# A change to a kernel

A Trainium2 kernel in raw Bass for eight cores. Each change is traced through the code before it is run; then its result is given, and at the end why.

## The inputs

From the reference program:

~~~python
kernel_name = 'mk_seq_postln_d1_jaxref_1024_aa1f2e'
def setup_inputs(seed: int = 0):
    np.random.seed(seed)
    _w = jnp.asarray
    def _L0_attn_setup():
        import jax, jax.numpy as jnp
        import numpy as np
        B, T, D = (8, 2048, 1024)
        K_SIZE = 1024
        key = jax.random.key(seed)
        ks = jax.random.split(key, 4)
        s = 0.02
        return {'minibatch': jax.random.normal(ks[0], (B, T, D), dtype=jnp.float32), 'Wq': jax.random.normal(ks[1], (D, K_SIZE), dtype=jnp.float32) * s, 'bq': jnp.zeros((K_SIZE,), dtype=jnp.float32), 'Wk': jax.random.normal(ks[2], (D, K_SIZE), dtype=jnp.float32) * s, 'bk': jnp.zeros((K_SIZE,), dtype=jnp.float32), 'Wv': jax.random.normal(ks[3], (D, D), dtype=jnp.float32) * s, 'bv': jnp.zeros((D,), dtype=jnp.float32)}
    _L0_attn_in = _L0_attn_setup()
    def _L0_ffn_setup():
        import jax, jax.numpy as jnp
        import numpy as np
        D_MODEL = 1024
        M = 64
        INNER = 16
        key = jax.random.key(seed)
        ks = jax.random.split(key, 9)
        def init(k, shape, fan_in):
            bound = 1.0 / np.sqrt(fan_in)
            return jax.random.uniform(k, shape, jnp.float32, -bound, bound)
        x = jax.random.normal(ks[0], (16, 4096, D_MODEL), dtype=jnp.float32)
        Win = init(ks[1], (D_MODEL, M), D_MODEL)
        bin_ = init(ks[2], (M,), D_MODEL)
        W1 = init(ks[3], (M, INNER), 1)
        b1 = init(ks[4], (M, INNER), 1)
        W2 = init(ks[5], (M, INNER), INNER)
        b2 = init(ks[6], (M,), INNER)
        Wout = init(ks[7], (M, D_MODEL), M)
        bout = init(ks[8], (D_MODEL,), M)
        return {'x': x, 'Win': Win, 'bin_': bin_, 'W1': W1, 'b1': b1, 'W2': W2, 'b2': b2, 'Wout': Wout, 'bout': bout}
    _L0_ffn_in = _L0_ffn_setup()
    _d = {
        "L0_attn_minibatch": _L0_attn_in["minibatch"],
        "L0_attn_Wq": _L0_attn_in["Wq"],
        "L0_attn_bq": _L0_attn_in["bq"],
        "L0_attn_Wk": _L0_attn_in["Wk"],
        "L0_attn_bk": _L0_attn_in["bk"],
        "L0_attn_Wv": _L0_attn_in["Wv"],
        "L0_attn_bv": _L0_attn_in["bv"],
        "L0_ffn_Win": _L0_ffn_in["Win"],
        "L0_ffn_bin_": _L0_ffn_in["bin_"],
        "L0_ffn_W1": _L0_ffn_in["W1"],
        "L0_ffn_b1": _L0_ffn_in["b1"],
        "L0_ffn_W2": _L0_ffn_in["W2"],
        "L0_ffn_b2": _L0_ffn_in["b2"],
        "L0_ffn_Wout": _L0_ffn_in["Wout"],
        "L0_ffn_bout": _L0_ffn_in["bout"],
    }
    _x0 = _d["L0_attn_minibatch"]
    _d["L0_attn_minibatch"] = jax.random.normal(jax.random.fold_in(jax.random.key(seed), 1), (8, 2048, 1024), dtype=_x0.dtype)
    del _x0
    return _d
~~~

## The kernel

This version passes the check below. Parts that the changes do not touch are left out, as marked.

~~~python
import numpy as np
import concourse.bass as bass
import concourse.mybir as mybir
from concourse.bass_utils import run_bass_kernel_spmd
from contextlib import ExitStack
F32 = mybir.dt.float32
BF16 = mybir.dt.bfloat16
AF = mybir.ActivationFunctionType
ALU = mybir.AluOpType
AX = mybir.AxisListType
T, D = 2048, 1024
NT, NDC = 16, 8
M, INNER = 64, 16
NXS = 8
VS = D + M
CW = [T - 128 * jc for jc in range(NT)]
COFF = [sum(CW[:jc]) for jc in range(NT)]
PTOT = sum(CW)
NCH = [2 if w > 1024 else 1 for w in CW]
CH0 = [sum(NCH[:jc]) for jc in range(NT)]
LATE = 12
NRA = 5
BANK6, BANK7 = 6 * 512, 7 * 512
def chunk(jc, c):
    return COFF[jc] + 1024 * c, min(1024, CW[jc] - 1024 * c)
# ... lines 26 to 47 left out
SLOT = big_slots()
BASE = [0, 1024, 2048]
def build_nc(debug=False):
    nc = bass.Bass("TRN2", target_bir_lowering=False)
    def din(name, shape):
        return nc.dram_tensor(name, shape, F32, kind="ExternalInput").ap()
    x_h = din("x", [T, D])
    xt_h = din("xt", [4, NDC, 128, 512])
    wqT_h = din("wqT", [D, D])
    wkT_h = din("wkT", [D, D])
    wv_h = din("wv", [D, D])
    wvT_h = din("wvT", [D, D])
    bq_h = din("bqT", [128, 8])
    bk_h = din("bkT", [128, 8])
    bv_h = din("bvT", [128, 8])
    bvr_h = din("bvr", [1, D])
    win_h = din("win", [D, M])
    bin_h = din("bin2", [128, 1])
    w1c_h = din("w1c", [128, 8])
    b1c_h = din("b1c", [128, 8])
    w2d_h = din("w2d", [128, 8 * M])
    b2c_h = din("b2c", [M, 1])
    wout_h = din("wout", [M, D])
    boutr_h = din("boutr", [1, D])
    mask_h = din("mask", [128, 128])
    ident_h = din("ident", [128, 128])
    z_h = nc.dram_tensor("z", [T, D], F32, kind="ExternalOutput").ap()
    left, right, sems = ExitStack(), ExitStack(), ExitStack()
    def sbl(name, shape, dtype):
        return left.enter_context(nc.sbuf_tensor(name + "_sb", shape, dtype, side="left"))
    def sem(name):
        return sems.enter_context(nc.semaphore(name))
    ps = left.enter_context(nc.psum_tensor("ps", [128, 4096], F32))
    xT = sbl("xT", [128, NDC * T], BF16)
    Kp = sbl("Kp", [128, NDC * T], BF16)
    V = sbl("V", [128, NT * VS], BF16)
    P = sbl("P", [128, PTOT], BF16)
    B = sbl("B", [128, NDC * D], BF16)
    bvb = sbl("bvb", [128, D], BF16)
    mask = sbl("mask", [128, 128], BF16)
    ident = sbl("ident", [128, 128], BF16)
    onesm = sbl("onesm", [128, 128], BF16)
    winc = sbl("winc", [128, NDC * M], BF16)
    winc2 = sbl("winc2", [128, NDC * M], BF16)
    WU = sbl("WU", [128, NDC * 65], BF16)
    w2d = sbl("w2d", [128, 8 * M], BF16)
# ... lines 94 to 96 left out
    b1x = sbl("b1x", [128, 8], F32)
    bin2 = sbl("bin2", [128, 1], F32)
    b2c = sbl("b2c", [M, 1], F32)
    b2x = sbl("b2x", [M, 1], F32)
    nb1 = sbl("nb1", [128, 8], F32)
    b1h = sbl("b1h", [128, 8], BF16)
    bq = sbl("bq", [128, 8], BF16)
    bk = sbl("bk", [128, 8], BF16)
    bv = sbl("bv", [128, 8], BF16)
    bvw = sbl("bvw", [128, M], F32)
    w_s = sbl("w_s", [128, 8], F32)
    qk_s = sbl("qk_s", [128, 1], F32)
    c_s = sbl("c_s", [128, 16], F32)
    eps = sbl("eps", [128, 1], F32)
    nm0 = sbl("nm0", [128, 16], F32)
# ... lines 112 to 127 left out
    wv = r1.enter_context(nc.sbuf_tensor("wv_sb", [128, NDC * D], BF16, side="right"))
    wkT = r1.enter_context(nc.sbuf_tensor("wkT_sb", [128, NDC * D], BF16, side="right"))
    wqT = r1.enter_context(nc.sbuf_tensor("wqT_sb", [128, NDC * D], BF16, side="right"))
    wvf = Kp[:, :].bitcast(F32)
    x0f = P[:, 0:8192].bitcast(F32)
    wvT = P[:, 8192:16384]
    bvrep = P[:, 16384:17408]
    bkrep = Kp[:, 0:D]
    winf = B[:, 0:2 * NDC * M].bitcast(F32)
    bvrf = B[M:M + 1, 2048:4096].bitcast(F32)
    bvrh = B[M:M + 1, 4096:5120]
    sWv = [sem(f"sWv{k}") for k in range(8)]
    sX0 = [sem(f"sX0_{k}") for k in range(8)]
    sX1 = [sem(f"sX1_{k}") for k in range(4)]
    sX2, sX3, sBv, sWvT = sem("sX2"), sem("sX3"), sem("sBv"), sem("sWvT")
    sWk = [sem(f"sWk{k}") for k in range(8)]
    sWq = [sem(f"sWq{k}") for k in range(8)]
    sCst, sFfn, sFb, sWin, sZst = sem("sCst"), sem("sFfn"), sem("sFb"), sem("sWin"), sem("sZst")
    sXs = [sem(f"sXs{k}") for k in range(NXS)]
    pV, pCs, pB, pW, pU, pK, pVw = (sem("pV"), sem("pCs"), sem("pB"), sem("pW"), sem("pU"),
                                    sem("pK"), sem("pVw"))
    pS, pSp, pR, pT, pG, pO = sem("pS"), sem("pSp"), sem("pR"), sem("pT"), sem("pG"), sem("pO")
    vX0, vV, vRep, vWc, vWu, vU, vVw, vSet, vOne = (
        sem("vX0"), sem("vV"), sem("vRep"), sem("vWc"), sem("vWu"), sem("vU"), sem("vVw"),
        sem("vSet"), sem("vOne"))
    vB1, vH, pB2 = sem("vB1"), sem("vH"), sem("pB2")
    vMax, vMin, vEb, vSum, vRc, vR0, vSc = (sem("vMax"), sem("vMin"), sem("vEb"), sem("vSum"),
                                            sem("vRc"), sem("vR0"), sem("vSc"))
    vY, vNm, vS, vG, vZp, vNm2, vZ = (sem("vY"), sem("vNm"), sem("vS"), sem("vG"), sem("vZp"),
                                      sem("vNm2"), sem("vZ"))
    aWv, aB, aK, aEx, aF0, aSq, aLn, aRs, aH, aSq2, aLn2, aRs2 = (
        sem("aWv"), sem("aB"), sem("aK"), sem("aEx"), sem("aF0"), sem("aSq"), sem("aLn"),
        sem("aRs"), sem("aH"), sem("aSq2"), sem("aLn2"), sem("aRs2"))
    pRh, pOh, vBn, vMv = sem("pRh"), sem("pOh"), sem("vBn"), sem("vMv")
    vRh, vZh = sem("vRh"), sem("vZh")
    vBr, pBv, aBv = sem("vBr"), sem("pBv"), sem("aBv")
    emptied = {}
    def pair(k):
        return ps[:, k * 1024:(k + 1) * 1024]
    csum = ps[:, BANK6:BANK6 + 64]
    bvwp = ps[:, BANK6 + 64:BANK6 + 128]
    wp, up, qkp = BANK6 + 128, BANK6 + 136, BANK6 + 144
    VWP = (1024, 1024 + 512, BANK6 + 256)
    BP = (3, 2, 0, 1, 2, 0, 1, 2)
    KP = (0, 1, 2, 0)
    VWT = ((0, 7), (7, 7), (14, 2))
    with nc.Block() as block:
        xT3 = xT[:, :].rearrange("p (c t) -> p c t", c=NDC)
        xt4 = xt_h.rearrange("b c p t -> b p c t")
        V3 = V[:, :].rearrange("p (t v) -> p t v", t=NT)
        WU3 = WU[:, :].rearrange("p (c m) -> p c m", c=NDC)
        @block.gpsimd
        def _(g):
            g.wait_ge(sX0[5], 16)
            for k in range(4):
                g.dma_start(out=xT3[:, 2 * k:2 * k + 2, 512:1024],
                            in_=xt4[1, :, 2 * k:2 * k + 2, :]).then_inc(sX1[k], 16)
            g.dma_start(out=xT3[:, :, 1024:1536], in_=xt4[2, :, :, :]).then_inc(sX2, 16)
            g.dma_start(out=xT3[:, :, 1536:2048], in_=xt4[3, :, :, :]).then_inc(sX3, 16)
            g.dma_start(out=bq[:, :], in_=bq_h).then_inc(sCst, 16)
            g.dma_start(out=bk[:, :], in_=bk_h).then_inc(sCst, 16)
            g.dma_start(out=bv[:, :], in_=bv_h).then_inc(sCst, 16)
            for kc in range(NDC):
                g.dma_start(out=wkT[:, kc * D:(kc + 1) * D],
                            in_=wkT_h[kc * 128:(kc + 1) * 128, :]).then_inc(sWk[kc], 16)
                g.dma_start(out=wqT[:, kc * D:(kc + 1) * D],
                            in_=wqT_h[kc * 128:(kc + 1) * 128, :]).then_inc(sWq[kc], 16)
            g.dma_start(out=wvT.rearrange("p (c o) -> p c o", c=NDC),
                        in_=wvT_h.rearrange("(c p) o -> p c o", p=128)).then_inc(sWvT, 16)
            g.dma_start(out=mask[:, :], in_=mask_h).then_inc(sFfn, 16)
            g.dma_start(out=ident[:, :], in_=ident_h).then_inc(sFfn, 16)
            g.dma_start(out=w2d[:, :], in_=w2d_h).then_inc(sFfn, 16)
            g.dma_start(out=wout[0:M, :], in_=wout_h).then_inc(sFfn, 16)
            g.dma_start(out=wout[M:M + 1, :], in_=boutr_h).then_inc(sFfn, 16)
        @block.tensor
        def _(t):
            def vmm(tt, vt, kc, k):
                return t.matmul(ps[:, k * 1024 + vt * 512:k * 1024 + vt * 512 + 512],
                                xT[:, kc * T + tt * 128:kc * T + tt * 128 + 128],
                                wv[:, kc * D + vt * 512:kc * D + vt * 512 + 512],
                                start=(kc == 0), stop=(kc == 7))
            t.wait_ge(vSet, 2)
            t.wait_ge(vBr, 1)
            for vt in range(2):
                ins = t.matmul(ps[:, 3 * 1024 + vt * 512:3 * 1024 + vt * 512 + 512],
                               gTs[M:M + 1, 0:128], bvrh[:, vt * 512:(vt + 1) * 512],
                               start=True, stop=True)
            ins.then_inc(pBv, 1)
            for kc in range(6):
                t.wait_ge(vX0, kc + 1)
                t.wait_ge(aWv, kc + 1)
                for tt in range(4):
                    if kc == 0 and tt == 3:
                        t.wait_ge(aBv, 1)
                    for vt in range(2):
                        vmm(tt, vt, kc, tt)
            t.wait_ge(vX0, 8)
            t.wait_ge(aWv, 8)
            for tt in range(4):
                for vt in range(2):
                    for kc in (6, 7):
                        ins = vmm(tt, vt, kc, tt)
                ins.then_inc(pV, 1)
            for h in range(2):
                for kc in range(NDC):
                    if h == 0 and kc % 2 == 0:
                        t.wait_ge(sX1[kc // 2], 16)
                    for tt in (4 + 2 * h, 5 + 2 * h):
                        if kc == 0:
                            t.wait_ge(vV, tt - 4 + 1)
                        for vt in range(2):
                            ins = vmm(tt, vt, kc, tt - 4)
                        if kc == 7:
                            ins.then_inc(pV, 1)
            for tt in range(8, 16):
                if tt == 8:
                    t.wait_ge(sX2, 16)
                if tt == 12:
                    t.wait_ge(sX3, 16)
                k = (tt - 8) % 3
                t.wait_ge(vV, 4 + k + 1 if tt < 11 else tt - 3 + 1)
                for vt in range(2):
                    for kc in range(NDC):
                        ins = vmm(tt, vt, kc, k)
                ins.then_inc(pV, 1)
                if tt == 13:
                    t.wait_ge(vV, 8)
                    t.wait_ge(vOne, 2)
                    t.wait_ge(sWin, 16)
                    for kc in range(NDC):
                        ins = t.matmul(csum, onesm[:, :], winc2[:, kc * M:(kc + 1) * M],
                                       start=(kc == 0), stop=(kc == 7))
                    ins.then_inc(pCs, 1)
            t.wait_ge(sCst, 48)
            def bmm(dc, h, kc):
                o = BP[dc] * 1024 + h * 512
                return t.matmul(ps[:, o:o + 512],
                                wkT[:, kc * D + dc * 128:kc * D + dc * 128 + 128],
                                wqT[:, kc * D + h * 512:kc * D + h * 512 + 512],
                                start=(kc == 0), stop=(kc == 7))
            t.wait_ge(vWc, 1)
            for kc in range(6):
                t.wait_ge(sWk[kc], 16)
                t.wait_ge(sWq[kc], 16)
                for dc in range(4):
                    if kc == 0 and dc >= 1:
                        t.wait_ge(vV, 13 + dc)
                    for h in range(2):
                        bmm(dc, h, kc)
            t.wait_ge(sWk[6], 16)
            t.wait_ge(sWq[6], 16)
            t.wait_ge(sWk[7], 16)
            t.wait_ge(sWq[7], 16)
            for dc in range(4):
                for h in range(2):
                    for kc in (6, 7):
                        ins = bmm(dc, h, kc)
                ins.then_inc(pB, 1)
            for dc in range(4, NDC):
                t.wait_ge(aB, (2, 3, 4, 5)[dc - 4])
                for h in range(2):
                    for kc in range(NDC):
                        ins = bmm(dc, h, kc)
                ins.then_inc(pB, 1)
                for d2 in (2 * dc - 8, 2 * dc - 7):
                    for kc in range(NDC):
                        t.matmul(ps[:, wp + d2:wp + d2 + 1],
                                 wqT[:, kc * D + d2 * 128:kc * D + d2 * 128 + 128],
                                 bk[:, kc:kc + 1], start=(kc == 0), stop=(kc == 7))
                    for kc in range(NDC):
                        t.matmul(ps[:, up + d2:up + d2 + 1],
                                 wkT[:, kc * D + d2 * 128:kc * D + d2 * 128 + 128],
                                 bq[:, kc:kc + 1], start=(kc == 0), stop=(kc == 7))
            t.wait_ge(vRep, 2)
            for kc in range(NDC):
                t.matmul(ps[:, qkp:qkp + 1], bkrep[:, kc * 128:(kc + 1) * 128],
                         bq[:, kc:kc + 1], start=(kc == 0), stop=(kc == 7))
            t.wait_ge(vWc, 2)
            for kc in range(NDC):
                ins = t.matmul(bvwp, bvrep[:, kc * 128:(kc + 1) * 128],
                               winc[:, kc * M:(kc + 1) * M], start=(kc == 0), stop=(kc == 7))
            ins.then_inc(pW, 1)
            t.wait_ge(sWvT, 16)
            for dc in range(NDC):
                for kc in range(NDC):
# ... lines 313 to 316 left out
            for u in range(4):
                k = KP[u]
                if u == 0:
                    t.wait_ge(aB, 8)
                if u == 3:
                    t.wait_ge(aK, 2)
# ... lines 323 to 347 left out
        def _(v):
            v.memset(onesm[:, :], -1.0 / D).then_inc(vOne, 1)
            v.memset(eps[:, :], 1e-5).then_inc(vSet, 1)
            v.memset(gTs[M:M + 1, :], 1.0).then_inc(vSet, 1)
            v.wait_ge(sBv, 16)
            v.tensor_copy(bvrh, bvrf).then_inc(vBr, 1)
            for kc in range(NDC):
                v.wait_ge(sX0[kc], 16)
                v.tensor_copy(xT3[:, kc, 0:512], x0f[:, kc * 512:(kc + 1) * 512]).then_inc(vX0, 1)
            v.wait_ge(aBv, 1)
            def vevac(tt, k):
                v.wait_ge(pV, tt + 1)
                v.tensor_tensor(V3[:, tt, 0:D], pair(k), bvb[:, :], ALU.add).then_inc(vV, 1)
            for tt in range(8):
                vevac(tt, tt % 4)
            for tt in range(8, 16):
                vevac(tt, (tt - 8) % 3)
                if tt == 11:
                    v.wait_ge(sWin, 16)
                    v.tensor_copy(winc2[:, :], winf).then_inc(vOne, 1)
                if tt == 14:
                    v.wait_ge(pCs, 1)
                    v.tensor_tensor(winc[:, :].rearrange("p (c m) -> p c m", c=NDC),
                                    winf.rearrange("p (c m) -> p c m", c=NDC),
                                    csum.unsqueeze(1).to_broadcast([128, NDC, M]),
                                    ALU.add).then_inc(vWc, 1)
                    v.wait_ge(vWc, 1)
                    v.tensor_scalar(winc2[:, :], winc[:, :], 2.0, None, ALU.mult).then_inc(vWc, 1)
            v.wait_ge(sFb, 64)
            v.scalar_tensor_tensor(b1x[:, :], w1c[:, :], bin2[:, 0:1], b1c[:, :],
                                   ALU.mult, ALU.add).then_inc(vB1, 1)
            v.wait_ge(vB1, 1)
            v.tensor_scalar(nb1[:, :], b1x[:, :], -1.0, None, ALU.mult).then_inc(vB1, 1)
            v.tensor_copy(b1h[:, :], b1x[:, :]).then_inc(vB1, 1)
            v.wait_ge(sCst, 48)
            v.tensor_copy(bkrep.rearrange("p (c m) -> p c m", c=NDC),
                          bk[:, :].unsqueeze(2).to_broadcast([128, NDC, 128])).then_inc(vRep, 1)
            v.tensor_copy(bvrep.rearrange("p (c m) -> p c m", c=NDC),
                          bv[:, :].unsqueeze(2).to_broadcast([128, NDC, 128])).then_inc(vRep, 1)
            v.wait_ge(pW, 1)
            v.tensor_copy(w_s[:, :], ps[:, wp:wp + 8]).then_inc(vWu, 1)
            v.tensor_copy(WU3[:, :, 64:65], ps[:, up:up + 8].unsqueeze(2)).then_inc(vWu, 1)
            v.tensor_copy(qk_s[:, :], ps[:, qkp:qkp + 1]).then_inc(vWu, 1)
            v.tensor_copy(bvw[:, :], bvwp).then_inc(vWu, 1)
            v.wait_ge(pU, 1)
            v.tensor_copy(WU3[:, :, 0:M],
                          ps[:, BANK7:BANK7 + 512].rearrange("p (c m) -> p c m", c=NDC)
                          ).then_inc(vU, 2)
            v.wait_ge(vWu, 4)
            for n in range(3):
                t0, nt = VWT[n]
                src = ps[:, VWP[n]:VWP[n] + nt * 65].rearrange("p (t m) -> p t m", t=nt)
                v.wait_ge(pVw, n + 1)
                v.tensor_scalar(c_s[:, t0:t0 + nt].unsqueeze(2), src[:, :, 64:65], qk_s[:, 0:1],
                                None, ALU.add).then_inc(vVw, 1)
                v.tensor_tensor(V3[:, t0:t0 + nt, D:VS], src[:, :, 0:M],
                                bvw[:, :].unsqueeze(1).to_broadcast([128, nt, M]),
                                ALU.add).then_inc(vVw, 1)
        def k_evac(a, n, k):
            nt, u = n // 4, n % 4
            a.wait_ge(pK, n + 1)
            for h in range(2):
                oc = 2 * u + h
                a.activation(Kp[:, oc * T + nt * 512:oc * T + nt * 512 + 512],
                             ps[:, k * 1024 + h * 512:k * 1024 + h * 512 + 512],
                             AF.Identity, bias=w_s[:, oc:oc + 1], scale=1.0).then_inc(aK, 1)
        @block.scalar
        def _(a):
            a.dma_start(out=bvrf, in_=bvr_h).then_inc(sBv, 16)
            for kc in range(NDC):
                a.wait_ge(sWv[kc], 16)
                a.activation(wv[:, kc * D:(kc + 1) * D], wvf[:, kc * D:(kc + 1) * D],
                             AF.Identity).then_inc(aWv, 1)
                if kc == 0:
                    a.wait_ge(pBv, 1)
                    a.activation(bvb[:, :], pair(3), AF.Identity).then_inc(aBv, 1)
            for dc in range(NDC):
                a.wait_ge(pB, dc + 1)
                a.activation(B[:, dc * D:(dc + 1) * D], pair(BP[dc]),
                             AF.Identity).then_inc(aB, 1)
            a.wait_ge(vWu, 1)
            for u in range(4):
                k_evac(a, u, KP[u])
        @block.sync
        def _(s):
            for kc in range(NDC):
                s.dma_start(out=wvf[:, kc * D:(kc + 1) * D],
                            in_=wv_h[kc * 128:(kc + 1) * 128, :]).then_inc(sWv[kc], 16)
                s.dma_start(out=x0f[:, kc * 512:(kc + 1) * 512],
                            in_=xt_h[0, kc, :, :]).then_inc(sX0[kc], 16)
            s.wait_ge(sX1[0], 16)
            s.dma_start(out=winf.rearrange("p (c m) -> p c m", c=NDC),
                        in_=win_h.rearrange("(c p) m -> p c m", p=128)).then_inc(sWin, 16)
            s.dma_start(out=w1c[:, :], in_=w1c_h).then_inc(sFb, 16)
            s.dma_start(out=b1c[:, :], in_=b1c_h).then_inc(sFb, 16)
            s.dma_start(out=bin2[:, :], in_=bin_h).then_inc(sFb, 16)
            s.dma_start(out=b2c[:, :], in_=b2c_h).then_inc(sFb, 16)
        r1.close()
        def sbr(name, shape, dtype):
            return right.enter_context(nc.sbuf_tensor(name + "_sb", shape, dtype, side="right"))
        xs = sbr("xs", [128, NXS * D], F32)
        HT = sbr("HT", [128, 2 * D], BF16)
# ... lines 450 to 452 left out
        def xsl(it):
            return xs[:, (it % NXS) * D:(it % NXS + 1) * D]
        sp_ps = ps[:, BANK6:BANK6 + M]
        st_ps = ps[:, BANK7:BANK7 + 128]
        s2_ps = ps[:, BANK6 + 128:BANK6 + 256]
        def sb_tok(it):
            return sb2[:, (it % 2) * 128:(it % 2 + 1) * 128]
# ... lines 460 to 462 left out
        def _(t):
            def into(k, done):
                t.wait_ge(*emptied[k])
                emptied[k] = done
# ... lines 467 to 485 left out
            def kprime(n):
                nt, u = n // 4, n % 4
                k = SLOT["k", n]
                into(k, (aK, 2 * n + 2))
                for h in range(2):
                    oc = 2 * u + h
                    for kc in range(NDC):
                        ins = t.matmul(ps[:, k * 1024 + h * 512:k * 1024 + h * 512 + 512],
                                       B[:, kc * D + oc * 128:kc * D + oc * 128 + 128],
                                       xT[:, kc * T + nt * 512:kc * T + nt * 512 + 512],
                                       start=(kc == 0), stop=(kc == 7))
                ins.then_inc(pK, 1)
            def read_s(it):
# ... lines 499 to 509 left out
                ins.then_inc(pSp, 1)
            def read_v(it, vt, lo, hi):
                k = SLOT["r", it]
                if vt == 0 and lo == 0:
# ... lines 514 to 526 left out
            def ffn_t(it):
                t.wait_ge(vS, it + 1)
                if it == 0:
                    t.wait_ge(vB1, 4)
                t.matmul(s2_ps, sb_tok(it), ident[:, :], start=True, stop=True)
                t.matmul(st_ps, sb_tok(it), ident[:, :], start=True, stop=True).then_inc(pT, 1)
            def ffn_g(it):
                t.wait_ge(aH, NRA * (it + 1))
                t.wait_ge(vH, (8 - NRA) * (it + 1))
                for k in range(8):
                    ins = t.matmul(g_ps, w2d[:, k * M:(k + 1) * M],
                                   HT[:, (it % 2) * D + k * 128:(it % 2) * D + (k + 1) * 128],
                                   start=(k == 0), stop=(k == 7))
                ins.then_inc(pG, 1)
            def ffn_o(it):
                k = SLOT["o", it]
                t.wait_ge(vG, it + 1)
                into(k, (vZp, it + 1))
                for vt in range(2):
                    ins = t.matmul(ps[:, k * 1024 + vt * 512:k * 1024 + vt * 512 + 512],
                                   gTs[:, (it % 2) * 128:(it % 2 + 1) * 128],
                                   wout[:, vt * 512:(vt + 1) * 512], start=True, stop=True)
                    if it == 15 and vt == 0:
                        ins.then_inc(pOh, 1)
                ins.then_inc(pO, 1)
            def ffn_g_last(it):
                for n, k in enumerate((0, 5, 1, 6, 2, 7, 3, 4)):
                    if k < NRA:
                        t.wait_ge(aH, NRA * it + k + 1)
                    else:
                        t.wait_ge(vH, (8 - NRA) * it + k - NRA + 1)
                    ins = t.matmul(g15_ps, w2d[:, k * M:(k + 1) * M],
                                   HT[:, (it % 2) * D + k * 128:(it % 2) * D + (k + 1) * 128],
                                   start=(n == 0), stop=(n == 7))
                ins.then_inc(pG, 1)
# ... lines 562 to 607 left out
        def _(v):
            def smax(jc, c):
# ... lines 610 to 627 left out
                v.scalar_tensor_tensor(eb[:, 2 * jc + c:2 * jc + c + 1], src[:, jc:jc + 1],
                                       c_s[:, jc:jc + 1], c_s[:, jc:jc + 1],
                                       ALU.subtract, ALU.add).then_inc(vEb, 1)
            def scale(jc):
                if NCH[jc] == 2:
                    v.wait_ge(aF0, jc + 1)
                    v.wait_ge(aEx, CH0[jc] + 2)
                    v.scalar_tensor_tensor(St[:, jc:jc + 1], S_s[:, 2 * jc:2 * jc + 1],
                                           f0[:, jc:jc + 1], S_s[:, 2 * jc + 1:2 * jc + 2],
                                           ALU.mult, ALU.add).then_inc(vSum, 1)
                    v.wait_ge(vSum, jc + 1)
                    v.reciprocal(R1[:, jc:jc + 1], St[:, jc:jc + 1]).then_inc(vRc, 1)
                    v.wait_ge(vRc, jc + 1)
                    v.tensor_tensor(R0[:, jc:jc + 1], R1[:, jc:jc + 1], f0[:, jc:jc + 1],
                                    ALU.mult).then_inc(vR0, 1)
                    off, w = chunk(jc, 1)
                    v.tensor_scalar(P[:, off:off + w], P[:, off:off + w], R1[:, jc:jc + 1],
                                    1.0 / 32.0, ALU.mult, ALU.mult).then_inc(vSc, 1)
                    v.wait_ge(vR0, jc + 1)
                    off, w = chunk(jc, 0)
                    v.tensor_scalar(P[:, off:off + w], P[:, off:off + w], R0[:, jc:jc + 1],
                                    1.0 / 32.0, ALU.mult, ALU.mult).then_inc(vSc, 1)
                else:
                    v.wait_ge(aEx, CH0[jc] + 1)
# ... lines 652 to 654 left out
                    v.tensor_scalar(P[:, off:off + w], P[:, off:off + w], R1[:, jc:jc + 1],
                                    1.0 / 32.0, ALU.mult, ALU.mult).then_inc(vSc, 1)
            def resid(it):
                v.wait_ge(sXs[it % NXS], 16 * (it // NXS + 1))
                v.wait_ge(pR, it + 1)
                v.scalar_tensor_tensor(xsl(it), xsl(it), 2.0, pair(SLOT["r", it]),
                                       ALU.mult, ALU.add,
                                       accum_out=ysum[:, it:it + 1]).then_inc(vY, 1)
                v.wait_ge(vY, it + 1)
                v.tensor_scalar(nmean[:, it:it + 1], ysum[:, it:it + 1], -1.0 / D, None,
                                ALU.mult).then_inc(vNm, 1)
            def sev(it):
                v.wait_ge(aRs, it + 1)
                v.wait_ge(pSp, it + 1)
                if it >= 2:
                    v.wait_ge(pT, it - 1)
                v.tensor_scalar(sb_tok(it).rearrange("p (h m) -> p h m", h=2),
                                sp_ps.unsqueeze(1).to_broadcast([128, 2, M]),
                                rstd[:, it:it + 1], None, ALU.mult).then_inc(vS, 1)
            def gev(it):
                v.wait_ge(pG, it + 1)
                if it >= 2:
                    v.wait_ge(pO, it - 1)
                v.tensor_scalar(gTs[0:M, (it % 2) * 128:(it % 2) * 128 + 128],
                                g15_ps if it == 15 else g_ps,
                                b2x[:, 0:1], None, ALU.add).then_inc(vG, 1)
            def vrelu(it):
                v.wait_ge(pT, it + 1)
                if it >= 2:
                    v.wait_ge(pG, it - 1)
                for k in range(NRA, 8):
                    v.tensor_scalar(HT[:, (it % 2) * D + k * 128:(it % 2) * D + (k + 1) * 128],
                                    s2_ps, w1c[:, k:k + 1], nb1[:, k:k + 1],
                                    ALU.mult, ALU.max).then_inc(vH, 1)
            def zpre(it):
                v.wait_ge(pO, it + 1)
                v.scalar_tensor_tensor(xsl(it), xsl(it), rstd[:, it:it + 1],
                                       pair(SLOT["o", it]), ALU.mult, ALU.add,
                                       accum_out=ysum[:, 16 + it:17 + it]).then_inc(vZp, 1)
                v.wait_ge(vZp, it + 1)
                v.tensor_scalar(nmean[:, 16 + it:17 + it], ysum[:, 16 + it:17 + it], -1.0 / D,
                                None, ALU.mult).then_inc(vNm2, 1)
            def half(a, h):
                return a[:, h * 512:(h + 1) * 512]
            def resid_half(it, h):
                if h == 0:
                    v.wait_ge(sXs[it % NXS], 16 * (it // NXS + 1))
                    v.wait_ge(pRh, 1)
                else:
                    v.wait_ge(pR, it + 1)
                v.scalar_tensor_tensor(half(xsl(it), h), half(xsl(it), h), 2.0,
                                       half(pair(SLOT["r", it]), h),
                                       ALU.mult, ALU.add).then_inc(vRh, 1)
                v.wait_ge(vRh, h + 1)
                v.bn_stats(bst[:, 0, 6 * h:6 * h + 6], half(xsl(it), h)).then_inc(vBn, 1)
            def zpre_half(it, h):
                if h == 0:
                    v.wait_ge(pOh, 1)
                else:
                    v.wait_ge(pO, it + 1)
                v.scalar_tensor_tensor(half(xsl(it), h), half(xsl(it), h), rstd[:, it:it + 1],
                                       half(pair(SLOT["o", it]), h), ALU.mult, ALU.add
                                       ).then_inc(vZh, 1)
                v.wait_ge(vZh, h + 1)
                v.bn_stats(bst[:, 1, 6 * h:6 * h + 6], half(xsl(it), h)).then_inc(vBn, 1)
            def moments(n):
                v.wait_ge(vBn, 2 * n + 2)
                v.bn_aggr(mv[:, n, :], bst[:, n, :]).then_inc(vMv, 1)
            def norm2_half(it, h):
                v.wait_ge(aRs2, it + 1)
                v.tensor_scalar(half(xsl(it), h), half(xsl(it), h), mv[:, 1, 0:1],
                                rstd[:, 16 + it:17 + it], ALU.subtract, ALU.mult).then_inc(vZ, 1)
            def norm2(it):
                v.wait_ge(aRs2, it + 1)
                v.tensor_scalar(xsl(it), xsl(it), nmean[:, 16 + it:17 + it],
                                rstd[:, 16 + it:17 + it], ALU.add, ALU.mult).then_inc(vZ, 1)
            v.wait_ge(pB2, 1)
            v.tensor_tensor(b2x[:, :], b2c[:, :], ps[0:M, BANK7:BANK7 + 1],
                            ALU.add).then_inc(vB1, 1)
            v.wait_ge(vB1, 4)
            for s in range(LATE):
# ... lines 736 to 785 left out
            def sexp(jc, c):
                off, w = chunk(jc, c)
                n = CH0[jc] + c
                b = BASE[SLOT["s", jc, c]]
                a.wait_ge(vEb, n + 1)
                a.activation(P[:, off:off + w], ps[:, b:b + w], AF.Exp,
                             bias=eb[:, 2 * jc + c:2 * jc + c + 1], scale=1.0,
                             accum_out=S_s[:, 2 * jc + c:2 * jc + c + 1]).then_inc(aEx, 1)
                if c == 1:
                    a.activation(f0[:, jc:jc + 1], nm0[:, jc:jc + 1], AF.Exp,
                                 bias=nmr[:, jc:jc + 1], scale=-1.0).then_inc(aF0, 1)
# ... lines 797 to 820 left out
            def root(it, n, sLn, sRs):
                a.wait_ge(vMv, n + 1)
                a.activation(lnv[:, 16 * n + it:16 * n + it + 1], mv[:, n, 1:2], AF.Ln,
                             bias=eps[:, 0:1], scale=1.0).then_inc(sLn, 1)
                a.wait_ge(sLn, it + 1)
                a.activation(rstd[:, 16 * n + it:16 * n + it + 1],
                             lnv[:, 16 * n + it:16 * n + it + 1], AF.Exp,
                             scale=-0.5).then_inc(sRs, 1)
            def relu(it):
                a.wait_ge(pT, it + 1)
                if it >= 2:
                    a.wait_ge(pG, it - 1)
                for k in range(NRA):
                    a.activation(HT[:, (it % 2) * D + k * 128:(it % 2) * D + (k + 1) * 128],
                                 st_ps, AF.Relu, bias=b1x[:, k:k + 1],
                                 scale=w1c[:, k:k + 1]).then_inc(aH, 1)
# ... lines 837 to 865 left out
        def _(s):
            s.wait_ge(pU, 1)
            for it in range(NXS):
                s.dma_start(out=xsl(it), in_=x_h[it * 128:(it + 1) * 128, :]
                            ).then_inc(sXs[it], 16)
            for it in range(NT):
                if it == NT - 1:
                    for h in range(2):
                        s.wait_ge(vZ, it + h + 1)
                        s.dma_start(out=z_h[it * 128:(it + 1) * 128, h * 512:(h + 1) * 512],
                                    in_=xsl(it)[:, h * 512:(h + 1) * 512]).then_inc(sZst, 16)
                    break
                s.wait_ge(vZ, it + 1)
                s.dma_start(out=z_h[it * 128:(it + 1) * 128, :], in_=xsl(it)).then_inc(sZst, 16)
                if it + NXS < NT:
                    s.wait_ge(sZst, 16 * (it + 1))
                    s.dma_start(out=xsl(it + NXS),
                                in_=x_h[(it + NXS) * 128:(it + NXS + 1) * 128, :]
                                ).then_inc(sXs[it % NXS], 16)
            s.wait_ge(sZst, 16 * (NT + 1))
# ... lines 886 to 889 left out
def _host_layout(inputs):
    f32 = np.float32
    def get(name):
        return np.asarray(inputs[name], dtype=f32)
    def by_half(a):
        return a.reshape(M, 8, 2).transpose(2, 0, 1).reshape(128, 8)
    w2d = np.zeros((2, M, 8, M), dtype=f32)
    rows = np.arange(M)
    w2 = by_half(get("L0_ffn_W2")).reshape(2, M, 8)
    for hh in range(2):
        w2d[hh, rows, :, rows] = w2[hh]
    at = np.arange(128)
    d = {
        "wqT": get("L0_attn_Wq").T,
        "wkT": get("L0_attn_Wk").T,
        "wv": get("L0_attn_Wv"),
        "wvT": get("L0_attn_Wv").T,
        "bqT": get("L0_attn_bq").reshape(8, 128).T,
        "bkT": get("L0_attn_bk").reshape(8, 128).T,
        "bvT": get("L0_attn_bv").reshape(8, 128).T,
        "bvr": get("L0_attn_bv").reshape(1, D),
        "win": get("L0_ffn_Win"),
        "bin2": np.tile(get("L0_ffn_bin_").reshape(M, 1), (2, 1)),
        "w1c": by_half(get("L0_ffn_W1")),
        "b1c": by_half(get("L0_ffn_b1")),
        "w2d": w2d.reshape(128, 8 * M),
        "b2c": get("L0_ffn_b2").reshape(M, 1),
        "wout": get("L0_ffn_Wout"),
        "boutr": get("L0_ffn_bout").reshape(1, D),
        "mask": np.where(at[None, :] >= at[:, None], f32(0.0), f32(-1e30)),
        "ident": np.eye(128, dtype=f32),
    }
    return {k: np.ascontiguousarray(a) for k, a in d.items()}
def kernel(**inputs):
    xfull = np.ascontiguousarray(np.asarray(inputs["L0_attn_minibatch"], dtype=np.float32))
    shared = _host_layout(inputs)
    nc = build_nc()
# ... lines 927 to 936 left out
~~~

## The check

Each version is built for the chip and then run in the instruction-level simulator with its race detector on. The run must end, and the outputs must be finite and agree with the reference within bounds. A version can fail by a data race, a semaphore race, a deadlock, NaN or inf, wrong values, a read of memory that it has not written, or a refusal by the build. The simulator fills memory that was never written with NaN and refuses most reads of bytes that still belong to an earlier tile.

## Change 1, to the kernel above

~~~diff
--- before.py
+++ after.py
@@ -55,13 +55,11 @@
     xt_h = din("xt", [4, NDC, 128, 512])
     wqT_h = din("wqT", [D, D])
     wkT_h = din("wkT", [D, D])
-    wv_h = din("wv", [D, D])
+    wv_h = din("wv", [2, NDC, 128, 512])
     wvT_h = din("wvT", [D, D])
-    bq_h = din("bqT", [128, 8])
-    bk_h = din("bkT", [128, 8])
-    bv_h = din("bvT", [128, 8])
+    bqkv_h = din("bqkv", [128, 24])
     bvr_h = din("bvr", [1, D])
-    win_h = din("win", [D, M])
+    win_h = din("win", [128, NDC * M])
     bin_h = din("bin2", [128, 1])
     w1c_h = din("w1c", [128, 8])
     b1c_h = din("b1c", [128, 8])
@@ -100,9 +98,7 @@
     b2x = sbl("b2x", [M, 1], F32)
     nb1 = sbl("nb1", [128, 8], F32)
     b1h = sbl("b1h", [128, 8], BF16)
-    bq = sbl("bq", [128, 8], BF16)
-    bk = sbl("bk", [128, 8], BF16)
-    bv = sbl("bv", [128, 8], BF16)
+    bqkv = sbl("bqkv", [128, 24], BF16)
     bvw = sbl("bvw", [128, M], F32)
     w_s = sbl("w_s", [128, 8], F32)
     qk_s = sbl("qk_s", [128, 1], F32)
@@ -133,13 +129,17 @@
     wvT = P[:, 8192:16384]
     bvrep = P[:, 16384:17408]
     bkrep = Kp[:, 0:D]
-    winf = B[:, 0:2 * NDC * M].bitcast(F32)
+    winf = P[:, 0:2 * NDC * M].bitcast(F32)
+    x1f = P[:, 8192:16384].bitcast(F32)
+    bq, bk, bv = bqkv[:, 0:8], bqkv[:, 8:16], bqkv[:, 16:24]
     bvrf = B[M:M + 1, 2048:4096].bitcast(F32)
     bvrh = B[M:M + 1, 4096:5120]
-    sWv = [sem(f"sWv{k}") for k in range(8)]
+    sWv = [[sem(f"sWv{vt}_{k}") for k in range(8)] for vt in range(2)]
     sX0 = [sem(f"sX0_{k}") for k in range(8)]
-    sX1 = [sem(f"sX1_{k}") for k in range(4)]
-    sX2, sX3, sBv, sWvT = sem("sX2"), sem("sX3"), sem("sBv"), sem("sWvT")
+    sX1 = [sem(f"sX1_{k}") for k in range(8)]
+    sX2 = [sem(f"sX2_{k}") for k in range(4)]
+    sX3 = [sem(f"sX3_{k}") for k in range(4)]
+    sBv, sWvT, aX1 = sem("sBv"), sem("sWvT"), sem("aX1")
     sWk = [sem(f"sWk{k}") for k in range(8)]
     sWq = [sem(f"sWq{k}") for k in range(8)]
     sCst, sFfn, sFb, sWin, sZst = sem("sCst"), sem("sFfn"), sem("sFb"), sem("sWin"), sem("sZst")
@@ -164,11 +164,11 @@
     emptied = {}
     def pair(k):
         return ps[:, k * 1024:(k + 1) * 1024]
-    csum = ps[:, BANK6:BANK6 + 64]
+    csum = ps[:, BANK7:BANK7 + 64]
     bvwp = ps[:, BANK6 + 64:BANK6 + 128]
     wp, up, qkp = BANK6 + 128, BANK6 + 136, BANK6 + 144
     VWP = (1024, 1024 + 512, BANK6 + 256)
-    BP = (3, 2, 0, 1, 2, 0, 1, 2)
+    BP = (0, 1, 2, 3, 0, 1, 2, 0)
     KP = (0, 1, 2, 0)
     VWT = ((0, 7), (7, 7), (14, 2))
     with nc.Block() as block:
@@ -178,20 +178,18 @@
         WU3 = WU[:, :].rearrange("p (c m) -> p c m", c=NDC)
         @block.gpsimd
         def _(g):
-            g.wait_ge(sX0[5], 16)
-            for k in range(4):
-                g.dma_start(out=xT3[:, 2 * k:2 * k + 2, 512:1024],
-                            in_=xt4[1, :, 2 * k:2 * k + 2, :]).then_inc(sX1[k], 16)
-            g.dma_start(out=xT3[:, :, 1024:1536], in_=xt4[2, :, :, :]).then_inc(sX2, 16)
-            g.dma_start(out=xT3[:, :, 1536:2048], in_=xt4[3, :, :, :]).then_inc(sX3, 16)
-            g.dma_start(out=bq[:, :], in_=bq_h).then_inc(sCst, 16)
-            g.dma_start(out=bk[:, :], in_=bk_h).then_inc(sCst, 16)
-            g.dma_start(out=bv[:, :], in_=bv_h).then_inc(sCst, 16)
+            g.wait_ge(sX1[2], 16)
+            for b, sXb in ((2, sX2), (3, sX3)):
+                for k in range(4):
+                    g.dma_start(out=xT3[:, 2 * k:2 * k + 2, b * 512:b * 512 + 512],
+                                in_=xt4[b, :, 2 * k:2 * k + 2, :]).then_inc(sXb[k], 16)
+            g.dma_start(out=bqkv[:, :], in_=bqkv_h).then_inc(sCst, 16)
             for kc in range(NDC):
                 g.dma_start(out=wkT[:, kc * D:(kc + 1) * D],
                             in_=wkT_h[kc * 128:(kc + 1) * 128, :]).then_inc(sWk[kc], 16)
                 g.dma_start(out=wqT[:, kc * D:(kc + 1) * D],
                             in_=wqT_h[kc * 128:(kc + 1) * 128, :]).then_inc(sWq[kc], 16)
+            g.wait_ge(aX1, 8)
             g.dma_start(out=wvT.rearrange("p (c o) -> p c o", c=NDC),
                         in_=wvT_h.rearrange("(c p) o -> p c o", p=128)).then_inc(sWvT, 16)
             g.dma_start(out=mask[:, :], in_=mask_h).then_inc(sFfn, 16)
@@ -213,65 +211,46 @@
                                gTs[M:M + 1, 0:128], bvrh[:, vt * 512:(vt + 1) * 512],
                                start=True, stop=True)
             ins.then_inc(pBv, 1)
-            for kc in range(6):
-                t.wait_ge(vX0, kc + 1)
-                t.wait_ge(aWv, kc + 1)
-                for tt in range(4):
-                    if kc == 0 and tt == 3:
-                        t.wait_ge(aBv, 1)
-                    for vt in range(2):
-                        vmm(tt, vt, kc, tt)
-            t.wait_ge(vX0, 8)
-            t.wait_ge(aWv, 8)
-            for tt in range(4):
+            def vpass(b, vt):
+                for kc in range(6):
+                    landed(b, vt, kc)
+                    for i in range(4):
+                        if kc == 0 and b == 0 and i == 3:
+                            t.wait_ge(aBv, 1)
+                        if kc == 0 and b >= 1:
+                            t.wait_ge(vV, 8 * (b - 1) + 4 * vt + i + 1)
+                        vmm(4 * b + i, vt, kc, i)
+                landed(b, vt, 6)
+                landed(b, vt, 7)
+                for i in range(4):
+                    for kc in (6, 7):
+                        ins = vmm(4 * b + i, vt, kc, i)
+                    ins.then_inc(pV, 1)
+            def landed(b, vt, kc):
+                if b == 0:
+                    if vt == 0:
+                        t.wait_ge(vX0, kc + 1)
+                    t.wait_ge(aWv, 8 * vt + kc + 1)
+                if b == 1 and vt == 0:
+                    t.wait_ge(aX1, kc + 1)
+                if b >= 2 and vt == 0:
+                    t.wait_ge((sX2, sX3)[b - 2][kc // 2], 16)
+            for b in range(4):
                 for vt in range(2):
-                    for kc in (6, 7):
-                        ins = vmm(tt, vt, kc, tt)
-                ins.then_inc(pV, 1)
-            for h in range(2):
-                for kc in range(NDC):
-                    if h == 0 and kc % 2 == 0:
-                        t.wait_ge(sX1[kc // 2], 16)
-                    for tt in (4 + 2 * h, 5 + 2 * h):
-                        if kc == 0:
-                            t.wait_ge(vV, tt - 4 + 1)
-                        for vt in range(2):
-                            ins = vmm(tt, vt, kc, tt - 4)
-                        if kc == 7:
-                            ins.then_inc(pV, 1)
-            for tt in range(8, 16):
-                if tt == 8:
-                    t.wait_ge(sX2, 16)
-                if tt == 12:
-                    t.wait_ge(sX3, 16)
-                k = (tt - 8) % 3
-                t.wait_ge(vV, 4 + k + 1 if tt < 11 else tt - 3 + 1)
-                for vt in range(2):
-                    for kc in range(NDC):
-                        ins = vmm(tt, vt, kc, k)
-                ins.then_inc(pV, 1)
-                if tt == 13:
-                    t.wait_ge(vV, 8)
-                    t.wait_ge(vOne, 2)
-                    t.wait_ge(sWin, 16)
-                    for kc in range(NDC):
-                        ins = t.matmul(csum, onesm[:, :], winc2[:, kc * M:(kc + 1) * M],
-                                       start=(kc == 0), stop=(kc == 7))
-                    ins.then_inc(pCs, 1)
-            t.wait_ge(sCst, 48)
+                    vpass(b, vt)
+            t.wait_ge(sCst, 16)
             def bmm(dc, h, kc):
                 o = BP[dc] * 1024 + h * 512
                 return t.matmul(ps[:, o:o + 512],
                                 wkT[:, kc * D + dc * 128:kc * D + dc * 128 + 128],
                                 wqT[:, kc * D + h * 512:kc * D + h * 512 + 512],
                                 start=(kc == 0), stop=(kc == 7))
-            t.wait_ge(vWc, 1)
             for kc in range(6):
                 t.wait_ge(sWk[kc], 16)
                 t.wait_ge(sWq[kc], 16)
                 for dc in range(4):
-                    if kc == 0 and dc >= 1:
-                        t.wait_ge(vV, 13 + dc)
+                    if kc == 0:
+                        t.wait_ge(vV, 29 + dc)
                     for h in range(2):
                         bmm(dc, h, kc)
             t.wait_ge(sWk[6], 16)
@@ -284,12 +263,19 @@
                         ins = bmm(dc, h, kc)
                 ins.then_inc(pB, 1)
             for dc in range(4, NDC):
-                t.wait_ge(aB, (2, 3, 4, 5)[dc - 4])
+                t.wait_ge(aB, (1, 2, 3, 5)[dc - 4])
                 for h in range(2):
                     for kc in range(NDC):
                         ins = bmm(dc, h, kc)
                 ins.then_inc(pB, 1)
-                for d2 in (2 * dc - 8, 2 * dc - 7):
+                if dc == 5:
+                    t.wait_ge(aB, 4)
+                    t.wait_ge(vOne, 2)
+                    for kc in range(NDC):
+                        ins = t.matmul(csum, onesm[:, :], winc2[:, kc * M:(kc + 1) * M],
+                                       start=(kc == 0), stop=(kc == 7))
+                    ins.then_inc(pCs, 1)
+                for d2 in ((), (0, 1), (2, 3, 4), (5, 6, 7))[dc - 4]:
                     for kc in range(NDC):
                         t.matmul(ps[:, wp + d2:wp + d2 + 1],
                                  wqT[:, kc * D + d2 * 128:kc * D + d2 * 128 + 128],
@@ -355,35 +341,33 @@
                 v.wait_ge(sX0[kc], 16)
                 v.tensor_copy(xT3[:, kc, 0:512], x0f[:, kc * 512:(kc + 1) * 512]).then_inc(vX0, 1)
             v.wait_ge(aBv, 1)
-            def vevac(tt, k):
-                v.wait_ge(pV, tt + 1)
-                v.tensor_tensor(V3[:, tt, 0:D], pair(k), bvb[:, :], ALU.add).then_inc(vV, 1)
-            for tt in range(8):
-                vevac(tt, tt % 4)
-            for tt in range(8, 16):
-                vevac(tt, (tt - 8) % 3)
-                if tt == 11:
+            for n in range(32):
+                tt, vt = 4 * (n // 8) + n % 4, n // 4 % 2
+                v.wait_ge(pV, n + 1)
+                v.tensor_tensor(V3[:, tt, vt * 512:vt * 512 + 512],
+                                pair(n % 4)[:, vt * 512:vt * 512 + 512],
+                                bvb[:, vt * 512:vt * 512 + 512], ALU.add).then_inc(vV, 1)
+                if n == 19:
                     v.wait_ge(sWin, 16)
                     v.tensor_copy(winc2[:, :], winf).then_inc(vOne, 1)
-                if tt == 14:
-                    v.wait_ge(pCs, 1)
-                    v.tensor_tensor(winc[:, :].rearrange("p (c m) -> p c m", c=NDC),
-                                    winf.rearrange("p (c m) -> p c m", c=NDC),
-                                    csum.unsqueeze(1).to_broadcast([128, NDC, M]),
-                                    ALU.add).then_inc(vWc, 1)
-                    v.wait_ge(vWc, 1)
-                    v.tensor_scalar(winc2[:, :], winc[:, :], 2.0, None, ALU.mult).then_inc(vWc, 1)
             v.wait_ge(sFb, 64)
             v.scalar_tensor_tensor(b1x[:, :], w1c[:, :], bin2[:, 0:1], b1c[:, :],
                                    ALU.mult, ALU.add).then_inc(vB1, 1)
             v.wait_ge(vB1, 1)
             v.tensor_scalar(nb1[:, :], b1x[:, :], -1.0, None, ALU.mult).then_inc(vB1, 1)
             v.tensor_copy(b1h[:, :], b1x[:, :]).then_inc(vB1, 1)
-            v.wait_ge(sCst, 48)
+            v.wait_ge(sCst, 16)
             v.tensor_copy(bkrep.rearrange("p (c m) -> p c m", c=NDC),
-                          bk[:, :].unsqueeze(2).to_broadcast([128, NDC, 128])).then_inc(vRep, 1)
+                          bk.unsqueeze(2).to_broadcast([128, NDC, 128])).then_inc(vRep, 1)
             v.tensor_copy(bvrep.rearrange("p (c m) -> p c m", c=NDC),
-                          bv[:, :].unsqueeze(2).to_broadcast([128, NDC, 128])).then_inc(vRep, 1)
+                          bv.unsqueeze(2).to_broadcast([128, NDC, 128])).then_inc(vRep, 1)
+            v.wait_ge(pCs, 1)
+            v.tensor_tensor(winc[:, :].rearrange("p (c m) -> p c m", c=NDC),
+                            winf.rearrange("p (c m) -> p c m", c=NDC),
+                            csum.unsqueeze(1).to_broadcast([128, NDC, M]),
+                            ALU.add).then_inc(vWc, 1)
+            v.wait_ge(vWc, 1)
+            v.tensor_scalar(winc2[:, :], winc[:, :], 2.0, None, ALU.mult).then_inc(vWc, 1)
             v.wait_ge(pW, 1)
             v.tensor_copy(w_s[:, :], ps[:, wp:wp + 8]).then_inc(vWu, 1)
             v.tensor_copy(WU3[:, :, 64:65], ps[:, up:up + 8].unsqueeze(2)).then_inc(vWu, 1)
@@ -414,13 +398,19 @@
         @block.scalar
         def _(a):
             a.dma_start(out=bvrf, in_=bvr_h).then_inc(sBv, 16)
+            for vt in range(2):
+                for kc in range(NDC):
+                    o = kc * D + vt * 512
+                    a.wait_ge(sWv[vt][kc], 16)
+                    a.activation(wv[:, o:o + 512], wvf[:, o:o + 512],
+                                 AF.Identity).then_inc(aWv, 1)
+                    if vt == 0 and kc == 0:
+                        a.wait_ge(pBv, 1)
+                        a.activation(bvb[:, :], pair(3), AF.Identity).then_inc(aBv, 1)
             for kc in range(NDC):
-                a.wait_ge(sWv[kc], 16)
-                a.activation(wv[:, kc * D:(kc + 1) * D], wvf[:, kc * D:(kc + 1) * D],
-                             AF.Identity).then_inc(aWv, 1)
-                if kc == 0:
-                    a.wait_ge(pBv, 1)
-                    a.activation(bvb[:, :], pair(3), AF.Identity).then_inc(aBv, 1)
+                a.wait_ge(sX1[kc], 16)
+                a.activation(xT3[:, kc, 512:1024], x1f[:, kc * 512:(kc + 1) * 512],
+                             AF.Identity).then_inc(aX1, 1)
             for dc in range(NDC):
                 a.wait_ge(pB, dc + 1)
                 a.activation(B[:, dc * D:(dc + 1) * D], pair(BP[dc]),
@@ -431,13 +421,18 @@
         @block.sync
         def _(s):
             for kc in range(NDC):
-                s.dma_start(out=wvf[:, kc * D:(kc + 1) * D],
-                            in_=wv_h[kc * 128:(kc + 1) * 128, :]).then_inc(sWv[kc], 16)
+                s.dma_start(out=wvf[:, kc * D:kc * D + 512],
+                            in_=wv_h[0, kc, :, :]).then_inc(sWv[0][kc], 16)
                 s.dma_start(out=x0f[:, kc * 512:(kc + 1) * 512],
                             in_=xt_h[0, kc, :, :]).then_inc(sX0[kc], 16)
-            s.wait_ge(sX1[0], 16)
-            s.dma_start(out=winf.rearrange("p (c m) -> p c m", c=NDC),
-                        in_=win_h.rearrange("(c p) m -> p c m", p=128)).then_inc(sWin, 16)
+            for kc in range(NDC):
+                s.dma_start(out=wvf[:, kc * D + 512:(kc + 1) * D],
+                            in_=wv_h[1, kc, :, :]).then_inc(sWv[1][kc], 16)
+            for kc in range(NDC):
+                s.dma_start(out=x1f[:, kc * 512:(kc + 1) * 512],
+                            in_=xt_h[1, kc, :, :]).then_inc(sX1[kc], 16)
+            s.wait_ge(vX0, 8)
+            s.dma_start(out=winf, in_=win_h).then_inc(sWin, 16)
             s.dma_start(out=w1c[:, :], in_=w1c_h).then_inc(sFb, 16)
             s.dma_start(out=b1c[:, :], in_=b1c_h).then_inc(sFb, 16)
             s.dma_start(out=bin2[:, :], in_=bin_h).then_inc(sFb, 16)
@@ -902,13 +897,12 @@
     d = {
         "wqT": get("L0_attn_Wq").T,
         "wkT": get("L0_attn_Wk").T,
-        "wv": get("L0_attn_Wv"),
+        "wv": get("L0_attn_Wv").reshape(NDC, 128, 2, 512).transpose(2, 0, 1, 3),
         "wvT": get("L0_attn_Wv").T,
-        "bqT": get("L0_attn_bq").reshape(8, 128).T,
-        "bkT": get("L0_attn_bk").reshape(8, 128).T,
-        "bvT": get("L0_attn_bv").reshape(8, 128).T,
+        "bqkv": np.concatenate([get("L0_attn_" + n).reshape(8, 128).T
+                                for n in ("bq", "bk", "bv")], axis=1),
         "bvr": get("L0_attn_bv").reshape(1, D),
-        "win": get("L0_ffn_Win"),
+        "win": get("L0_ffn_Win").reshape(NDC, 128, M).transpose(1, 0, 2).reshape(128, NDC * M),
         "bin2": np.tile(get("L0_ffn_bin_").reshape(M, 1), (2, 1)),
         "w1c": by_half(get("L0_ffn_W1")),
         "b1c": by_half(get("L0_ffn_b1")),
~~~

### Trace

1. Hunks in order.
 - Inputs: `wv_h` becomes [2, 8, 128, 512], three bias inputs become `bqkv_h` [128, 24], and `win_h` becomes [128, 512].
 - Tiles: `bq`, `bk`, `bv` become slices of one `bqkv`.
 - Views: `winf` moves from B to P columns 0:1024, and `x1f` is new on P 8192:16384. `sWv` has 16 semaphores, `sX1` 8, `sX2` and `sX3` 4 each; `aX1` is new.
 - PSUM: `csum` moves from bank 6 to bank 7; `BP` becomes (0,1,2,3,0,1,2,0).
 - gpsimd: loads x blocks 2 and 3 in quarters, one `bqkv` DMA, and waits `aX1` 8 before `wvT`.
 - tensor: V is computed in eight half passes; csum moves after dc 5; the w/u columns are redistributed.
 - vector: 32 half evacuations; `winc` is formed after the replications.
 - scalar: wv is cast in halves, then x block 1 is cast.
 - sync: new load order. Host: matching layouts.

2. Host shapes. `reshape(NDC, 128, 2, 512).transpose(2, 0, 1, 3)` puts Wv row kc*128+p, column vt*512+j at [vt, kc, p, j]. Sync copies [0, kc] to `wvf[:, kc*D:kc*D+512]` and [1, kc] to the next 512, so `wvf` holds the same matrix as before. `win` by `transpose(1, 0, 2)` gives column c*64+m, which is the (c m) order that `winf.rearrange` uses. `bqkv` concatenates three [128, 8] blocks; slices 0:8, 8:16, 16:24 follow the order bq, bk, bv. All three sync loads are fp32 to fp32; the casting loads (`xT3`, `bqkv`) stay on gpsimd. The Trainium skill's DMA page allows casting only from GpSimd, and this obeys it.

3. Does `winf` clobber x block 0? P 0:1024 in bf16 is fp32 columns 0:512, exactly `x0f` for kc 0. Sync issues the load after `s.wait_ge(vX0, 8)`, and vX0 8 follows all eight vector copies, each of which waited its `sX0`. Both the read and the older DMA write are ordered before it.

4. Who reads `winf`, and when is it overwritten? Vector at n==19 waits `sWin` and copies it to `winc2`; the later `winc` add reads it again. The next writer of those P columns is `sexp`, behind `vEb`, which vector raises later. Vector has waited `vWc` 1 by then, so the read has completed.

5. `x1f` shares P 8192:16384 with `wvT`. Sync writes x1f, scalar waits `sX1[kc]` and casts to `xT3[:, kc, 512:1024]`, raising `aX1`. Gpsimd's `g.wait_ge(aX1, 8)` stands before the `wvT` DMA. `bvrep` begins at 16384 and does not overlap. PTOT is 128*136 = 17408, so all views fit.

6. Could that gpsimd wait block itself? The loads of wkT and wqT come before it, and scalar's casts need only sync's loads, plus `pBv` early on. `pBv` needs `vBr`, which needs scalar's own first DMA. There is no cycle here.

7. V passes, counts by hand. Pass b=0, vt=0, kc=0 waits vX0 1 and aWv 1, writes banks 0, 2, 4, and at i=3 waits `aBv` before bank 6, which scalar reads for `bvb`. Pass vt=1 starts on aWv 9: scalar has cast eight first halves and then one second half. The last waits aWv 16. Each accumulation covers kc 0..5 and then 6, 7 in the same bank, with no other `start` in that bank between them.

8. Reuse. Evacuation n takes tt = 4*(n//8)+n%4 and vt = n//4%2, the order in which `ins.then_inc(pV, 1)` fires. For b=1, vt=0, i=0 (n=8) the wait is vV 1, evacuation 0, same bank. For b=2, vt=1, i=2 (n=22) it is 8+4+2+1 = 15, evacuation 14, same bank. For b=3, vt=1, i=3 (n=31) it is 16+4+3+1 = 24, evacuation 23. Each bank is free before its `start`, and vector reads a bank tensor is not writing.

9. x data per pass: b=1 waits aX1 kc+1; b=2 waits `sX2[kc//2]` and b=3 `sX3[kc//2]`, each with one DMA of 16 covering chunks 2k and 2k+1. The vt=1 passes follow on the same engine. Each semaphore is fed by one DMA, so no other DMA can fill its count.

10. B products. dc 0..3 use pairs 0..3 and wait vV 29..32. vV 29+dc is evacuation 28+dc, the second half of pair dc; the first half was 24+dc. Then dc 4 on pair 0 waits aB 1, dc 5 on pair 1 aB 2, dc 6 on pair 2 aB 3, and dc 7 on pair 0 (last used by dc 4) aB 5. All agree with scalar's evacuation of `pair(BP[dc])`.

11. Pair 3 holds dc 3, and csum and the w/u columns live there. Does anything enter banks 6 or 7 before evacuation? The list `((), (0, 1), (2, 3, 4), (5, 6, 7))` gives none at dc 4; at dc 5 `t.wait_ge(aB, 4)` precedes both csum and the first w/u columns. All eight columns are covered. These groups run one after another, so a later `start` clears bits only of finished groups and leaves data intact, as the Trainium skill's PSUM page states.

12. csum against vector. Vector waits `pCs`, reads bank 7, and meanwhile tensor writes bank 6 and pairs 2 and 0. The U products, which vector later reads from BANK7, come after tensor's `t.wait_ge(vWc, 2)`. vWc 2 follows `v.wait_ge(vWc, 1)`, so the csum read is over. The old tensor wait on vWc 1 before dc 0 guarded csum in pair 3; that hazard is now carried by this wait.

13. Removed waits: `sWin` on tensor; `winc2` comes through vOne 2 (memset plus the copy behind sWin).

14. Deadlock of the middle section: tensor reaches csum needing aB 4, which scalar gives after pB 4; vector sits at `pCs` having already raised vRep 2. Tensor then passes vRep 2 and vWc 2 and raises pW. Before that, vector's `sFb` and `sCst` come from DMAs ahead of any dependent wait. The chain moves forward.

15. Kp and B overlays. `bkrep` overwrites wvf for kc 0; vector has passed pV 32, which required aWv 16. K evacuations follow pK, after tensor's bkrep matmuls. B no longer holds winf; bvrf and bvrh were consumed before `pBv`, which scalar waited for. Tensor waits aB 8 before u=0, covering every pair in `KP`.

16. Semaphore names printed come to about 132, under the 256 on the core, of which some are reserved. New operands are legal: scalar reads SBUF fp32, and the half evacuation has one PSUM input. Hidden tensor lines that might use an old vV count stand behind tensor's own vV 32.

17. Weighing: no fault was met. The riskiest new access is csum in bank 7 beside dc 3's pair 3, closed by `t.wait_ge(aB, 4)` and, for the next writer, `t.wait_ge(vWc, 2)`. The overlay of x1f by wvT is closed by `g.wait_ge(aX1, 8)`. The version is expected to pass.

Verdict before the run: it passes the check (chance of passing: 89 in 100).

### Result

The version passed the check. It also gave the right result on a Trainium2 chip.

## Why change 1 passed

A near version failed with a data race:

~~~text
PsumBankConflict: PSUM bank conflict (core 0): DVE READ(ps) and the earlier PE WRITE(ps) both use PSUM bank 6, partitions 0-31, and nothing orders them: the earlier instruction is PE instruction #391 and engine DVE is only synchronized with PE instructions through #362.
Prior Instruction I-572 :  PE Matmult out=[dt.float32@ps_set+3209:[[4096, 128], [1, 1]]] in=[dt.bfloat16@bqkv_sb_set+4:[[24, 128], [1, 1]], dt.bfloat16@wkT_sb_set+4224:[[8192, 128], [1, 128]]] start_tensor_calc=False stop_tensor_calc=False tile_size=(128, 128) tile_position=(0, 0) 
[cut]
~~~

From that version to this one:

~~~diff
--- before.py
+++ after.py
@@ -165,5 +165,5 @@
     def pair(k):
         return ps[:, k * 1024:(k + 1) * 1024]
-    csum = ps[:, BANK6:BANK6 + 64]
+    csum = ps[:, BANK7:BANK7 + 64]
     bvwp = ps[:, BANK6 + 64:BANK6 + 128]
     wp, up, qkp = BANK6 + 128, BANK6 + 136, BANK6 + 144
~~~

The easiest break is `csum`. Its matmuls raise `pCs` at `dc == 5`; vector then reads `csum` to form `winc`. TensorE does not wait: it goes on to w/u columns 0 and 1, which lie in bank 6 (`wp, up`), and next waits on `vWc` only at `t.wait_ge(vWc, 2)`. With `csum = ps[:, BANK7:BANK7 + 64]` the read is in another bank, and the printed later writers of bank 7 follow that wait.

The near version differs only in `BANK6`. Its message fits exactly: offset 3209 is 3072 + 137, that is `up` + 1; bqkv offset 4 and wkT offset 4224 give kc 4, d2 1. The DVE read is not named, but its place is fixed: the matmul at kc 4, d2 1 is the 29th after the last `csum` matmul (8 + 8 + 8 + 5), and 391 - 29 = 362, the last PE instruction DVE is synchronized with. So DVE has waited for `pCs` and not yet for `pW`, and its one PSUM read there is `csum`'s, in bank 6 beside that matmul.

The rule, stated by both the message and the Trainium skill's PSUM page, goes by bank, not columns: two engines on one bank and quadrant must be ordered. In the kernel before the change `csum` was in bank 6 too, but `t.wait_ge(vWc, 1)` stood before the first B products and so before every w/u column. The change removes that wait and moves the bank instead.

The trace in hindsight. The forecast was right. Steps 11 and 12 decided it: step 12 notes that tensor writes bank 6 while vector reads bank 7, and names `t.wait_ge(vWc, 2)` as what holds off bank 7's next writer. They did not ask what `csum` in bank 6 would do; the near version shows it.

Step 15, "`bkrep` overwrites wvf for kc 0", is too wide: 1024 bf16 columns are 512 fp32, the first half of kc 0; harmless. Step 2's "All three sync loads" counts too few: sync fills `wvf`, `x0f`, `x1f` and `winf`, all fp32, besides the small constants; harmless. The other numbers recount, the 132 semaphores included.

Step 12's order of the U products and step 16's remark on hidden tensor lines rest partly on left-out lines; the pass shows no fault there.

To carry over. When a change moves a PSUM result between other matmuls and drops the wait after it, list every bank and quadrant TensorE writes between the result's semaphore and the next wait that covers the reader's read, and check that none is the reader's, whatever the columns.
